# A change to a kernel

A Trainium2 kernel in raw Bass. Each change is traced through the code before it is run; then its result is given, and at the end why.

## The inputs

From the reference program:

~~~python
kernel_name = 'mk_decoder_preln_d1_seqx_r4_24f6f0'
~~~

The reference program's inputs, by name, type and shape:

~~~text
x: float32 [2, 1024, 256]
ctx_1024: float32 [2, 77, 256]
L0_attn_qkv_w: float32 [256, 768]
L0_attn_qkv_b: float32 [768]
L0_attn_out_w: float32 [256, 256]
L0_attn_out_b: float32 [256]
L0_attn_g_attn: float32 [256]
L0_attn_b_attn: float32 [256]
L0_attn_g1: float32 [256]
L0_attn_b1: float32 [256]
L0_attn_g2: float32 [256]
L0_attn_b2: float32 [256]
L0_attn_w_ctx: float32 [256, 256]
L0_attn_w_x: float32 [256, 256]
L0_attn_b_inl: float32 [256]
L0_attn_ff_w1: float32 [256, 1024]
L0_attn_ff_b1: float32 [1024]
L0_attn_ff_w2: float32 [1024, 256]
L0_attn_ff_b2: float32 [256]
L0_xattn_Wq: float32 [256, 256]
L0_xattn_bq: float32 [256]
L0_xattn_Wk: float32 [256, 256]
L0_xattn_bk: float32 [256]
L0_xattn_Wv: float32 [256, 256]
L0_xattn_bv: float32 [256]
L0_xattn_Wo: float32 [256, 256]
L0_xattn_bo: float32 [256]
L0_ffn_W_in: float32 [2040, 256]
L0_ffn_b_in: float32 [2040]
L0_ffn_W_out: float32 [256, 2040]
~~~

## The kernel

This version passes the check below. Parts that the changes do not touch are left out, as marked.

~~~python
from contextlib import ExitStack
import concourse.bass as bass
from concourse import mybir
F32 = mybir.dt.float32
F32R = mybir.dt.float32r
BF16 = mybir.dt.bfloat16
ALU = mybir.AluOpType
ACT = mybir.ActivationFunctionType
AX_X = mybir.AxisListType.X
P = 128
BATCH, SEQ, D = 2, 1024, 256
TOK = BATCH * SEQ
KT = D // P
CH = 512
NCH = TOK // CH
# ... lines 16 to 18 left out
CTXP = 78
FF = 1024
FT = FF // P
NITER, DT = 8, 0.1
WPIECE = (KT * FF + FT * D) // NITER
# ... lines 24 to 27 left out
WT = 2 * P * KT + 2 * D
XQUADS = BATCH * KT * 2
XROWS = 3 * 2 * HD
CK = BATCH * CTXP
# ... lines 32 to 36 left out
for _name, _n in [("bqk", 4), ("g_attn", 2), ("b_attn", 2), ("bo", 2), ("g1", 2), ("b1", 2), ("binl", 2),
                  ("g2", 2), ("b2", 2), ("ffb1", FT), ("ffb2", 2), ("xbq", 2), ("xbk", 2), ("xbo", 2),
# ... lines 39 to 42 left out
QUADS = HT // 4
ITS = KT * BATCH
def layer(nc, a, out_t):
    r3 = nc.dram_tensor("r3", (ITS, HT, SEQ), F32).ap()
    xr3 = nc.dram_tensor("xr3", (BATCH * KT, HT, SEQ), F32).ap()
    ctx = ExitStack()
    with ctx:
        def sb(name, shape, dt=F32, stack=ctx):
            return stack.enter_context(nc.sbuf_tensor(name, shape, dt))
# ... lines 52 to 55 left out
        def sem(name):
            return ctx.enter_context(nc.semaphore(name))
        psum = ctx.enter_context(nc.psum_tensor("psum", [P, 8, CH], F32))
        pflat = psum[:].rearrange("p b n -> p (b n)")
        def bank(i, n=CH):
            return psum[:, i, 0:n]
# ... lines 62 to 69 left out
        vbias = sb("vbias", [P, D])
        b1_scaled = sb("b1_scaled", [P, KT])
        res = sb("res", [P, KT, TOK])
        nrm, nrm_lo = with_low("nrm", [P, KT, TOK])
        stage = sb("stage", [P, QUADS, SEQ])
# ... lines 75 to 82 left out
        w3 = sb("w3", [P, KT, 3 * D], F32, s_w3)
        def v_(name, i=0, rows=P):
            at = VEC[name][0] + i
            return vec[0:rows, at:at + 1]
# ... lines 87 to 105 left out
        wx4 = sb("wx4", [P, KT, 4 * D])
        sel = sb("sel", [P, 2 * P], BF16)
        xk2 = sb("xk2", [P, 2, KT, 4, CK], F32R)
        xvq = sb("xvq", [P, BATCH, KT * P // HD, 32])
        xsums = sb("xsums", [P, BATCH * KT, SEQ // HD])
        xrecip = sb("xrecip", [P, BATCH * KT, SEQ // HD])
# ... lines 112 to 121 left out
        ctx_t = early[:, 0, 0:KT * CK].rearrange("p (k n) -> p k n", k=KT)
        xk_hi = early[:, 0, KT * CK:2 * KT * CK].rearrange("p (k n) -> p k n", k=KT)
        xk_lo = early[:, 0, 2 * KT * CK:3 * KT * CK].rearrange("p (k n) -> p k n", k=KT)
        xvbias = early[:, 1, 0:D]
        sel_f = early[:, 1, D:2 * D]
        wx01 = early[:, 1, 2 * D:4 * D].rearrange("p (k n) -> p k n", k=KT)
# ... lines 128 to 136 left out
        xq_b = [None] * BATCH
# ... lines 138 to 153 left out
        quot_b = [sb(f"quot_b{b}", [P, 2, KT, SEQ], F32, s_late) for b in range(BATCH)]
# ... lines 155 to 160 left out
        wff, wff_lo = with_low("wff", [P, KT * FF + FT * D])
        wff_hi = sb("wff_hi", [P, KT * FF + FT * D])
        tree_hi = sb("tree_hi", [P, 2, KT, CH])
        xk_raw = stage[:].rearrange("p h n -> p (h n)")[:, 0:KT * 4 * CK]\
# ... lines 165 to 171 left out
        class Norm:
            total, mean, d_ready, sq, sqs, var, sd, rs, bc = [
                sem(f"ln_{s}") for s in ("total", "mean", "d_ready", "sq", "sqs", "var", "sd", "rs", "bc")]
            def __init__(self, at, src, ready, per, d, bank, signals, gain=None, plus=0,
                         scratch=scratch):
                self.src, self.ready, self.per, self.plus, self.d = src, ready, per, plus, d
                self.bank, self.gain, self.scratch = bank, gain, scratch
                self.at = at * NCH
                self.out, self.scaled, self.hi = [sem(f"ln{at + 1}_{n}") if n in signals else None
                                                  for n in ("out", "scaled", "hi")]
            def square(self, c):
                return self.scratch[:, :, c % 2 * CH:(c % 2 + 1) * CH]
            def sum_of(self, what, c):
                return self.scratch[:, what, (2 + c % 2) * CH:(3 + c % 2) * CH]
        res1, res2, res4, res5 = sem("res1"), sem("res2"), sem("res4"), sem("res5")
# ... lines 187 to 193 stand in the diff
            sem(n) for n in ("rs2", "r1sq", "v2", "sd2", "xl_ready", "b1_set")]
        qk_ps, qk_hi, qk_raw, qk_lo, v_ps, v_done, keys_one = [
            sem(n) for n in ("qk_ps", "qk_hi", "qk_raw", "qk_lo", "v_ps", "v_done", "keys_one")]
        mx_ps, mx_free, mx_row, mx_turned, mx_neg = [
            sem(n) for n in ("mx_ps", "mx_free", "mx_row", "mx_turned", "mx_neg")]
# ... lines 199 to 202 left out
        num_in = [[sem(f"num_in{b}{i}") for i in range(2)] for b in range(BATCH)]
        rec, rec_st = sem("rec"), sem("rec_st")
        den_in = [sem(f"den_in{b}") for b in range(BATCH)]
        xq_ps, xq_hi_s, xq_free, xk_ps, xk_hi_s, xk_free, xv_ps, xv_done = [
            sem(n) for n in ("xq_ps", "xq_hi_s", "xq_free", "xk_ps", "xk_hi_s", "xk_free", "xv_ps", "xv_done")]
# ... lines 208 to 214 left out
        y_ready, z_ps, u_ready, lag_ready, c_ps, c_ready, z_set = [
            sem(n) for n in ("y_ready", "z_ps", "u_ready", "lag_ready", "c_ps", "c_ready", "z_set")]
# ... lines 217 to 269 left out
        def skewed(*stages, chunks=NCH):
            for step in range(chunks + max(lag for _, lag in stages)):
                for stage, lag in stages:
                    if 0 <= step - lag < chunks:
                        stage(step - lag)
# ... lines 275 to 293 left out
        by_batch = [range(b * NCH // BATCH, (b + 1) * NCH // BATCH) for b in range(BATCH)]
# ... lines 295 to 298 left out
        UNITS = 2 * NCH
        def unit_at(u):
            return slice((u // 2) * CH, (u // 2 + 1) * CH)
        def state(n):
            return (nrm, act_u)[n % 2]
        def ff1_bank(m):
            return (2, 3, 0, 1)[m % 4]
        def piece(i):
            return slice(i * WPIECE, (i + 1) * WPIECE)
        def pieces_in(n):
# ... lines 309 to 314 stand in the diff
            return xq_b[c // 2][:, part, m, c % 2 * CH:(c % 2 + 1) * CH]
        def xq_bank(c):
            return (6, 7, 7, 7)[c]
        def slot_of(n, i):
# ... lines 319 to 346 left out
        def _(sp):
            for c in range(NCH):
                if c == 1:
                    sp.wait_ge(c_in, 16 * 4)
                sp.dma_start(nrm[:, :, c * CH:(c + 1) * CH], a["xT"][:, :, c * CH:(c + 1) * CH]).then_inc(x_in[c], 16)
# ... lines 352 to 377 left out
            def pack_self(n):
                b, m, qd = place(n)
                sp.wait_ge(o_done, 2 * n + 2)
                sp.dma_start(sums[64 * qd:64 * qd + 64, 2 * b + m, :], stage[HD:P:32, qd, :]).then_inc(sum_in[qd], 16)
                for h in range(4):
                    sp.dma_start(nrm[64 * qd + HD * h:64 * qd + HD * h + HD, m, b * SEQ:(b + 1) * SEQ],
                                 stage[32 * h:32 * h + HD, qd, :]).then_inc(num_in[b][qd], 16)
# ... lines 385 to 425 left out
            for t, n in ((wx4[:], "wx4"), (ctx_t, "ctxT"), (sel_f, "sel"), (xvbias, "xvbias")):
# ... lines 427 to 430 left out
            for r in range(3):
                for pair in range(4):
                    rows = slice(32 * pair, 32 * pair + 32)
                    sp.dma_start(xk_raw[32 * r:32 * r + 32, :, pair, :], (xk_lo if r == 1 else xk_hi)[rows])\
# ... lines 435 to 456 left out
            def pack_values(n):
                b, m, qd = cross(n)
                sp.wait_ge(xo_done, 2 * n + 2)
                for h in range(4):
                    sp.dma_start(quot_b[b][64 * qd + HD * h:64 * qd + HD * h + HD, 0, m, :],
                                 stage[32 * h:32 * h + HD, qd, :]).then_inc(xnum_in[qd], 16)
# ... lines 463 to 492 left out
            for c in range(NCH):
                sp.wait_ge(tree_out, c + 2)
                sp.dma_start(out_t[:, :, c * CH:(c + 1) * CH], res[:, :, c * CH:(c + 1) * CH]).then_inc(out_st, 16)
            sp.wait_ge(out_st, 16 * NCH)
        @block.gpsimd
        def _(pool):
# ... lines 499 to 546 left out
            pool.tensor_scalar(wx01[:], w3[:, :, 2 * D:3 * D], DT * DT, None, ALU.mult).then_inc(wx01_ready, 1)
# ... lines 548 to 559 left out
            for c in range(NCH):
                pool.wait_ge(ln3.d_ready, 2 * (ln3.at + c) + 2)
                for m in range(KT):
                    pool.tensor_tensor(res[:, m, cols_of(c)], res[:, m, cols_of(c)], x0[:, m, cols_of(c)], ALU.add)\
                        .then_inc(x0_added, 1)
            pool.wait_ge(xk_hi_s, KT)
            pool.wait_ge(c_ps, UNITS)
            for h in range(P // HD):
                ins = pool.tensor_scalar(kbd[:, h, :].rearrange("p (k n) -> p k n", k=KT), xk_hi, v_("hmask", h),
# ... lines 569 to 572 left out
            for j in range(2):
                ins = pool.tensor_scalar(xk2[0:XROWS + 2, j].rearrange("p m s n -> p (m s) n"),
                                         xk_raw[0:XROWS + 2].rearrange("p m s n -> p (m s) n"),
                                         v_("jmask", j, XROWS + 2), None, ALU.mult)
            ins.then_inc(xkeys, 1)
            pool.wait_ge(xkeys, 2)
            def pack_sums(n):
                b, m, qd = cross(n)
                pool.wait_ge(xo_done, 2 * n + 2)
                pool.dma_start(xsums[64 * qd:64 * qd + 64, 2 * b + m, :], stage[HD:P:32, qd, :]).then_inc(xsum_in[qd], 16)
# ... lines 583 to 607 left out
        def _(act):
# ... lines 609 to 612 left out
            def square(L):
                def chunk(c):
                    act.wait_ge(L.d_ready, 2 * (L.at + c) + 2)
                    if L.at + c >= 2:
                        act.wait_ge(L.sqs, L.at + c - 1)
                    act.activation(L.square(c), L.d[:, :, cols_of(c)], ACT.Square).then_inc(L.sq, 1)
                return chunk
            def deviation(L):
                def chunk(c):
                    act.wait_ge(L.var, L.at + c + 1)
                    if L.at + c >= 2:
                        act.wait_ge(L.rs, L.at + c - 1)
                    act.activation(sd[:, c % 2, 0, :], bank(L.bank(c), TPC), ACT.Sqrt, bias=v_("eps"))\
                        .then_inc(L.sd, 1)
                return chunk
            def second_deviation(c):
                act.wait_ge(v2, c + 1)
                act.activation(sd[:, c % 2, 1, :], sd[:, c % 2, 1, :], ACT.Sqrt, bias=v_("eps")).then_inc(sd2, 1)
            def first_bias(c):
                for k in range(KT):
                    act.wait_ge(ln1.scaled, 2 * c + k + 1)
                    act.activation(nrm[:, k, cols_of(c)], nrm[:, k, cols_of(c)], ACT.Identity, bias=v_("b_attn", k))\
                        .then_inc(ln1.out, 1)
            def qk_high(c, t):
# ... lines 637 to 641 left out
                act.activation(nat_hi[:, t, at].bitcast(F32R), qk_bank(c, t), ACT.Identity, bias=v_("bqk", t))\
                    .then_inc(qk_hi, 1)
                act.activation(nat_lo[:, t, at].bitcast(F32), qk_bank(c, t), ACT.Identity, bias=v_("bqk", t))\
# ... lines 645 to 651 left out
            square(ln1)(0)
            deviation(ln1)(0)
            square(ln1)(1)
            second_deviation(0)
            deviation(ln1)(1)
            second_deviation(1)
            first_bias(0)
            square(ln1)(2)
            qk_high(0, 2)
            first_bias(1)
            deviation(ln1)(2)
            qk_high(0, 0)
            square(ln1)(3)
# ... lines 665 to 668 left out
            deviation(ln1)(3)
# ... lines 670 to 677 left out
            def read_out(n, c):
# ... lines 679 to 684 left out
                act.activation(stage[:, qd, c * CH:(c + 1) * CH], bank(4), ACT.Copy).then_inc(o_done, 1)
            for n in range(XQUADS):
                for s, (c, kt, q0, diag, first, last) in enumerate(self_steps):
                    g = n * SSTEPS + s
                    for p in range(2):
                        act.wait_ge(st_ps, 2 * g + p + 1)
                        act.activation(prob[:, s % 2, p, :, q0:CH], psum[:, 2 * p:2 * p + 2, q0:CH], ACT.Exp, scale=SCALE)\
# ... lines 692 to 698 left out
                if n == 4:
                    act.wait_ge(qk_ps, len(QK_TILES))
                    for i, w in enumerate(("wo", "wctx", "wx")):
                        act.dma_start(w3[:, :, i * D:(i + 1) * D], a[w]).then_inc(w_out3, 16)
            read_out(XQUADS - 1, 1)
            def attention_out(c):
                for m in range(KT):
                    act.wait_ge(op_ps, 2 * c + m + 1)
                    act.activation(attn_o[:, m, cols_of(c)], bank(2 * (c % 2) + m), ACT.Identity, bias=v_("bo", m))\
                        .then_inc(ctx_ready, 1)
            def first_state(c):
                for k in range(KT):
                    act.wait_ge(b1_set, 1)
                    act.wait_ge(ln2.scaled, 2 * c + k + 1)
                    act.activation(nrm[:, k, cols_of(c)], nrm[:, k, cols_of(c)], ACT.Identity,
                                   bias=b1_scaled[:, k:k + 1], scale=1 / (DT * DT)).then_inc(y_ready, 1)
            def context_term(c):
                act.wait_ge(c_ps, 2 * c + 2)
                act.wait_ge(res1, c + 1)
                for m in range(KT):
                    act.activation(attn_o[:, m, cols_of(c)], bank(2 * c + m), ACT.Identity, bias=v_("binl", m))\
                        .then_inc(c_ready, 1)
            skewed((first_state, 5), (context_term, 6), (deviation(ln2), 3), (square(ln2), 2), (attention_out, 0))
            def drive(n, u):
                act.wait_ge(z_ps, UNITS * n + 2 * (u // 2) + 2)
                if n > 0:
                    act.wait_ge(lag_ready, UNITS * (n - 1) + u + 1)
                if n == 0:
                    act.activation(state(n + 1)[:, u % 2, unit_at(u)], bank(u), ACT.Tanh, bias=v_("binl", u % 2))\
                        .then_inc(u_ready, 1)
                else:
                    act.activation(state(n + 1)[:, u % 2, unit_at(u)], bank(u), ACT.Tanh).then_inc(u_ready, 1)
            def set_context(n, u):
                act.wait_ge(u_ready, UNITS * n + u + 1)
                act.activation(bank(u), attn_o[:, u % 2, unit_at(u)], ACT.Copy).then_inc(z_set, 1)
            for n in range(NITER):
                for c in range(NCH):
                    for u in (2 * c, 2 * c + 1):
                        drive(n, u)
                    if n < NITER - 1:
                        for u in (2 * c, 2 * c + 1):
                            set_context(n, u)
                    if n == NITER - 1 and c == 2:
                        square(ln3)(0)
                if n == 0:
                    act.wait_ge(wff_in, 16)
                for i in pieces_in(n):
                    act.activation(rounded(wff_hi[:, piece(i)]), wff[:, piece(i)], ACT.Copy).then_inc(wff_h, 1)
            def third_high(c):
                for k in range(KT):
                    act.wait_ge(ln3.scaled, 2 * c + k + 1)
                    act.activation(rounded(nrm_hi[:, c, k, :]), nrm[:, k, cols_of(c)], ACT.Identity,
                                   bias=v_("b2", k)).then_inc(ln3.hi, 1)
# ... lines 752 to 765 stand in the diff
                act.wait_ge(xq_ps, 2 * c + m + 1)
                act.wait_ge(x0_added, 2 * NCH)
                act.activation(rounded(xq_part(c, m, 0)), bank(xq_bank(c)), ACT.Identity, bias=v_("xbq", m))\
                    .then_inc(xq_hi_s, 1)
            for c in range(NCH):
                norm, nc = norm_beside(c)
                for m in range(FT + 1):
                    if m < FT:
                        act.wait_ge(ff1_ps, FT * c + m + 1)
                        if m == 0:
                            act.wait_ge(ff2_ps, c + 1)
                        act.activation(hid[:, m, :], bank(ff1_bank(m)), ACT.Gelu, bias=v_("ffb1", m)).then_inc(gelu, 1)
# ... lines 778 to 784 stand in the diff
                deviation(norm)(nc)
                if c == 2:
                    xq_high(0, 0)
                    xq_high(0, 1)
# ... lines 789 to 798 stand in the diff
                    if g >= 2:
                        act.wait_ge(xpv_ps, g - 1)
                    act.activation(xprob[0:CTX, g % 2, p, :, :], psum[0:CTX, 2 * p:2 * p + 2, :], ACT.Exp, scale=SCALE)\
                        .then_inc(xprob_ready, 1)
            def cross_out(g):
# ... lines 804 to 808 left out
                act.activation(stage[:, n % 2, g % 2 * CH:(g % 2 + 1) * CH], bank(4), ACT.Copy).then_inc(xo_done, 1)
            xq_high(2, 0)
            for g in range(2 * XQUADS):
# ... lines 812 to 816 left out
                if g == 1:
                    square(ln4)(3)
                if g == 2:
                    deviation(ln4)(3)
                if g in (4, 5):
                    xq_high(3, g - 4)
                if g in (13, 14):
                    square(ln5)(g - 13)
            deviation(ln5)(0)
            cross_out(2 * XQUADS - 1)
            deviation(ln5)(1)
            def tree_high(c):
# ... lines 829 to 831 left out
                act.activation(rounded(tree_hi[:, c % 2]), nrm[:, :, cols_of(c)], ACT.Copy).then_inc(ln5.hi, 1)
# ... lines 833 to 848 left out
            def last_norm(g):
                if g == 6:
                    square(ln5)(2)
                if g == 8:
                    deviation(ln5)(2)
                if g == 11:
                    tree_high(2)
                if g == 12:
                    square(ln5)(3)
                if g == 14:
                    deviation(ln5)(3)
# ... lines 860 to 863 left out
        def _(dve):
            def total(L):
                def chunk(c):
                    dve.wait_ge(*((x_in[c], 16) if L.ready is None else (L.ready, L.per * (c + 1) + L.plus)))
                    if L.at + c >= 2:
                        dve.wait_ge(L.mean, L.at + c - 1)
                    dve.tensor_tensor(L.sum_of(0, c), L.src[:, 0, cols_of(c)], L.src[:, 1, cols_of(c)], ALU.add)\
                        .then_inc(L.total, 1)
                return chunk
            def center(L):
                def chunk(c):
                    dve.wait_ge(L.mean, L.at + c + 1)
                    for k in range(KT):
                        dve.tensor_tensor(L.d[:, k, cols_of(c)], L.src[:, k, cols_of(c)], bank(L.bank(c)), ALU.subtract)\
                            .then_inc(L.d_ready, 1)
                return chunk
            def total_squares(L):
                def chunk(c):
                    dve.wait_ge(L.sq, L.at + c + 1)
                    if L.at + c >= 2:
                        dve.wait_ge(L.var, L.at + c - 1)
                    dve.tensor_tensor(L.sum_of(1, c), L.square(c)[:, 0], L.square(c)[:, 1], ALU.add).then_inc(L.sqs, 1)
                return chunk
            def invert(L):
                def chunk(c):
                    dve.wait_ge(L.sd, L.at + c + 1)
                    if L.at + c >= 2:
                        dve.wait_ge(L.bc, L.at + c - 1)
                    dve.reciprocal(rs[:, c % 2, 0, :], sd[:, c % 2, 0, :]).then_inc(L.rs, 1)
                return chunk
            def scale(L):
                def chunk(c):
                    dve.wait_ge(L.bc, L.at + c + 1)
                    for k in range(KT):
                        at, r = nrm[:, k, cols_of(c)], bank(L.bank(c))
                        if L.gain:
                            dve.scalar_tensor_tensor(at, at, v_(L.gain, k), r, ALU.mult, ALU.mult).then_inc(L.scaled, 1)
                        else:
                            dve.tensor_tensor(at, at, r, ALU.mult).then_inc(L.out, 1)
                return chunk
# ... lines 904 to 919 left out
            def scale_twice(c):
                dve.wait_ge(ln1.bc, c + 1)
                for k in range(KT):
                    at = res[:, k, cols_of(c)]
                    dve.tensor_tensor(at, at, bank(ln1.bank(c)), ALU.mult).then_inc(rs2, 1)
                dve.wait_ge(rs2, 2 * c + 2)
                for k in range(KT):
                    dve.scalar_tensor_tensor(nrm[:, k, cols_of(c)], res[:, k, cols_of(c)], v_("g_attn", k), bank(4),
                                             ALU.mult, ALU.mult).then_inc(ln1.scaled, 1)
# ... lines 929 to 951 left out
            def normalize(c):
# ... lines 953 to 956 left out
                num = nrm[:, :, cols_of(c)]
                dve.tensor_tensor(num, num, den[:, KT * b:KT * b + KT, at], ALU.mult).then_inc(attn_ready, 1)
            total(ln1)(0)
            center(ln1)(0)
            total(ln1)(1)
            total_squares(ln1)(0)
            center(ln1)(1)
            invert_first(0)
            total_squares(ln1)(1)
            invert_second(0)
            invert_first(1)
            total(ln1)(2)
            scale_twice(0)
            invert_second(1)
            center(ln1)(2)
            scale_twice(1)
            total_squares(ln1)(2)
            total(ln1)(3)
            invert_first(2)
            center(ln1)(3)
            dve.wait_ge(consts, 1)
            for u in range(SUNITS):
                maximum(0, u)
                if u == 1:
                    invert_second(2)
                    total_squares(ln1)(3)
# ... lines 983 to 1012 left out
            def add_attention(c):
                dve.wait_ge(ctx_ready, 2 * c + 2)
                at = cols_of(c)
                dve.tensor_tensor(res[:, :, at], attn_o[:, :, at], res[:, :, at], ALU.add).then_inc(res1, 1)
            skewed((normalize_late, 0), (scale(ln2), 5), (invert(ln2), 4), (total_squares(ln2), 3), (center(ln2), 2),
                   (add_attention, 1), (total(ln2), 1))
            def add_state(c):
                for m in range(KT):
                    dve.wait_ge(y_ready, UNITS * NITER + 2 * c + m + 1)
                    at = res[:, m, cols_of(c)]
                    dve.scalar_tensor_tensor(at, nrm[:, m, cols_of(c)], DT * DT, at, ALU.mult, ALU.add).then_inc(res2, 1)
            def third_low(c):
                for k in range(KT):
                    dve.wait_ge(ln3.hi, 2 * c + k + 1)
                    dve.scalar_tensor_tensor(rounded(nrm_lo[:, k, cols_of(c)]), nrm[:, k, cols_of(c)], v_("b2", k),
                                             nrm_hi[:, c, k, :], ALU.add, ALU.subtract).then_inc(ln3.out, 1)
            def advance(n, u):
                now, nxt = state(n)[:, u % 2, unit_at(u)], state(n + 1)[:, u % 2, unit_at(u)]
                dve.wait_ge(u_ready, UNITS * n + u + 1)
                if n == 0:
                    dve.scalar_tensor_tensor(nxt, now, 1 - DT * DT, nxt, ALU.mult, ALU.add).then_inc(y_ready, 1)
                else:
                    dve.wait_ge(lag_ready, UNITS * (n - 1) + u + 1)
                    dve.scalar_tensor_tensor(nxt, lag[:, u % 2, unit_at(u)], DT - 1, nxt, ALU.mult, ALU.add)\
                        .then_inc(y_ready, 1)
            def look_back(n, u):
                dve.wait_ge(y_ready, UNITS * (n + 1) + u + 1)
                dve.scalar_tensor_tensor(lag[:, u % 2, unit_at(u)], state(n + 1)[:, u % 2, unit_at(u)],
                                         -(2 - DT - DT * DT) / (1 - DT), state(n)[:, u % 2, unit_at(u)],
                                         ALU.mult, ALU.add).then_inc(lag_ready, 1)
            def split_low(i):
                dve.wait_ge(wff_h, i + 1)
                dve.tensor_tensor(rounded(wff_lo[:, piece(i)]), wff[:, piece(i)], wff_hi[:, piece(i)], ALU.subtract)\
                    .then_inc(wff_l, 1)
# ... lines 1047 to 1053 stand in the diff
                    dve.wait_ge(zeros_set, 5)
                    dve.tensor_tensor(xvq[0:CTX, b, :, 0:HD], bank(6 + b, D)[0:CTX].rearrange("p (h d) -> p h d", d=HD),
                                      xvbias[0:CTX, :].rearrange("p (h d) -> p h d", d=HD), ALU.add).then_inc(xv_done, 1)
            for n in range(NITER - 1):
                for c in range(NCH):
# ... lines 1059 to 1064 left out
            last = NITER - 1
            for c in range(NCH):
                if c == 2:
                    center(ln3)(0)
                if c == 3:
                    total_squares(ln3)(0)
                for u in (2 * c, 2 * c + 1):
                    advance(last, u)
                if c < 2:
                    add_state(c)
                    total(ln3)(c)
            center(ln3)(1)
            invert(ln3)(0)
# ... lines 1078 to 1088 stand in the diff
                dve.scalar_tensor_tensor(rounded(xq_part(c, m, 1)), bank(xq_bank(c)), v_("xbq", m),
                                         xq_part(c, m, 0), ALU.add, ALU.subtract).then_inc(xq_free, 1)
            def cross_max(n, i):
                at = slot_of(n, i)
                dve.wait_ge(xmx_ps, at + 1)
                dve.tensor_reduce(xrow_max[:, n % 2, :].rearrange("q (j p i) -> q p j i", j=2, p=2)[:, :, :, i],
                                  bank(slot_bank(at), 4 * CTXP).rearrange("q (p j k) -> q p j k", p=2, j=2),
# ... lines 1096 to 1100 left out
                    dve.wait_ge(xq2_in[(n - 2) % 3], q_loaded(n - 2))
                dve.tensor_scalar(neg_max[:, n % 2, :], bank(slot_bank(at), P)[0:32], -1.0, None, ALU.mult)\
                    .then_inc(xmx_free, 1)
            for c in range(NCH):
                norm, nc = norm_beside(c)
# ... lines 1106 to 1120 stand in the diff
                invert(norm)(nc)
# ... lines 1122 to 1135 stand in the diff
                if c == 3:
                    for i in range(8):
                        cross_max(0, i)
                    cross_max(1, 0)
                    cross_neg(0)
# ... lines 1141 to 1144 left out
                for m in range(KT):
                    at = res[:, m, cols_of(c)]
                    dve.scalar_tensor_tensor(at, bank(4 + m), v_("ffb2", m), at, ALU.add, ALU.add).then_inc(res4, 1)
            def add_cross(c, m):
                dve.wait_ge(xo_ps, 2 * c + m + 1)
                at = res[:, m, cols_of(c)]
                dve.scalar_tensor_tensor(at, bank(xo_bank(c, m)), v_("xbo", m), at, ALU.add, ALU.add).then_inc(res5, 1)
# ... lines 1152 to 1162 left out
            def tree_low(c):
                dve.wait_ge(ln5.hi, c + 1)
                at = cols_of(c)
                dve.tensor_tensor(rounded(nrm_lo[:, :, at]), nrm[:, :, at], tree_hi[:, c % 2], ALU.subtract)\
                    .then_inc(ln5.scaled, 1)
            cross_neg(1)
            total(ln4)(3)
            xq_low(2, 0)
            for g in range(2 * XQUADS):
# ... lines 1172 to 1174 left out
                if g == 4:
                    scale(ln4)(3)
# ... lines 1177 to 1181 left out
                if g == 1:
                    center(ln4)(3)
                if g == 2:
                    total_squares(ln4)(3)
                if g == 3:
                    invert(ln4)(3)
# ... lines 1188 to 1196 left out
                if g == 12:
                    normalize_cross(1)
                    add_cross(0, 1)
                    total(ln5)(0)
                    add_cross(1, 0)
                if g == 13:
                    center(ln5)(0)
                    add_cross(1, 1)
                    total(ln5)(1)
                if g == 14:
                    total_squares(ln5)(0)
                    center(ln5)(1)
                if g == 15:
                    total_squares(ln5)(1)
            invert(ln5)(0)
            scale(ln5)(0)
            tree_low(0)
            invert(ln5)(1)
            scale(ln5)(1)
# ... lines 1216 to 1225 left out
            def mask(st):
# ... lines 1227 to 1230 left out
                dve.scalar_tensor_tensor(masked[:, st.buf], psum[:, 4:6, :], 0.0, silu[:, st.buf],
# ... lines 1232 to 1235 left out
            def add_out(st):
# ... lines 1237 to 1239 left out
                dve.tensor_tensor(res[:, :, st.at], psum[:, 6:8, :], res[:, :, st.at], ALU.add).then_inc(tree_out, 1)
            def last_norm(g):
# ... lines 1242 to 1247 left out
                if g == 4:
                    add_cross(3, 0)
                    total(ln5)(2)
                if g == 5:
                    add_cross(3, 1)
                    total(ln5)(3)
                if g == 6:
                    center(ln5)(2)
                if g == 7:
                    total_squares(ln5)(2)
                if g == 9:
                    invert(ln5)(2)
                if g == 10:
                    scale(ln5)(2)
                if g == 11:
                    tree_low(2)
                if g == 12:
                    center(ln5)(3)
                if g == 13:
                    total_squares(ln5)(3)
                if g == 15:
                    invert(ln5)(3)
                if g == 16:
                    scale(ln5)(3)
# ... lines 1272 to 1275 left out
        def _(pe):
            pe.wait_ge(c_in, 64)
            def mean(L):
                def chunk(c):
                    pe.wait_ge(L.total, L.at + c + 1)
                    pe.matmul(bank(L.bank(c)), mean_w[:], L.sum_of(0, c), start=True, stop=True).then_inc(L.mean, 1)
                return chunk
            def variance(L):
                def chunk(c):
                    pe.wait_ge(L.sqs, L.at + c + 1)
                    for t in range(TPC):
                        mm = pe.matmul(bank(L.bank(c))[:, t:t + 1], L.sum_of(1, c)[:, t * P:(t + 1) * P],
                                       mean_w[:, 0:1], start=True, stop=True)
                    mm.then_inc(L.var, 1)
                return chunk
            def spread_out(L):
                def chunk(c):
                    pe.wait_ge(L.rs, L.at + c + 1)
                    if L is ln1 and c >= 1:
                        pe.wait_ge(L.scaled, 2 * c)
                    for i in range(2 if L is ln1 else 1):
                        for t in range(TPC):
                            mm = pe.matmul(bank((L.bank(c), 4)[i])[:, t * P:(t + 1) * P],
                                           rs[:, c % 2, i, t:t + 1].to_broadcast([P, P]), ident[:],
                                           start=True, stop=True)
                    mm.then_inc(L.bc, 1)
                return chunk
            def qk_projection(c, t):
# ... lines 1304 to 1310 left out
                for k in range(KT):
                    mm = pe.matmul(qk_bank(c, t), w3[:, k, t * P:(t + 1) * P], nrm[:, k, cols_of(c)],
                                   start=k == 0, stop=k == 1)
                mm.then_inc(qk_ps, 1)
            def values_of(u):
# ... lines 1316 to 1318 left out
                for t in range(2):
                    for k in range(KT):
                        at = (2 * u + t) * P
                        mm = pe.matmul(bank(2 + u % 2)[:, t * D:(t + 1) * D], nrm[:, k, at:at + P],
                                       w3[:, k, 2 * D:3 * D], start=k == 0, stop=k == 1)
# ... lines 1324 to 1362 left out
            def weigh(n, s):
# ... lines 1364 to 1373 left out
                for h in range(4):
                    mm = pe.matmul(psum[32 * h:32 * h + 32, 4, q0:CH], vq[:, qd, kt, h, :],
# ... lines 1376 to 1383 left out
            mean(ln1)(0)
            mean(ln1)(1)
            variance(ln1)(0)
            variance(ln1)(1)
            spread_out(ln1)(0)
            mean(ln1)(2)
            spread_out(ln1)(1)
            qk_projection(0, 2)
            qk_projection(0, 0)
            variance(ln1)(2)
            qk_projection(0, 3)
            mean(ln1)(3)
# ... lines 1396 to 1400 left out
            spread_out(ln1)(2)
            variance(ln1)(3)
# ... lines 1403 to 1406 left out
            for u in range(6, SUNITS):
                unit(0, u)
                if u == 9:
                    spread_out(ln1)(3)
# ... lines 1411 to 1450 left out
            def context_part(c):
                if c < 2:
                    pe.wait_ge(ctx_ready, 2 * c + 6)
                else:
                    pe.wait_ge(ln2.scaled, 2 * (c + 1))
                for m in range(KT):
                    for k in range(KT):
                        mm = pe.matmul(bank(2 * c + m), w3[:, k, D + m * P:D + (m + 1) * P], attn_o[:, k, cols_of(c)],
                                       start=k == 0, stop=k == 1)
                    mm.then_inc(c_ps, 1)
            skewed((project(w3, 0, nrm, attn_ready, 1, op_ps, lambda c: 2 * (c % 2), ctx_ready), 0),
                   (spread_out(ln2), 4), (variance(ln2), 3), (mean(ln2), 1), (context_part, 5))
            pe.wait_ge(wx01_ready, 1)
            def xq_projection(c, m):
                pe.wait_ge(ln4.out, 2 * c + 2)
                pe.wait_ge(xq_free, 2 * c + m)
                for k in range(KT):
                    mm = pe.matmul(bank(xq_bank(c)), wx4[:, k, m * P:(m + 1) * P], nrm[:, k, cols_of(c)],
                                   start=k == 0, stop=k == 1)
                mm.then_inc(xq_ps, 1)
            def cross_unit(n, i):
# ... lines 1472 to 1479 left out
                pe.matmul(bank(slot_bank(at), 4 * CTXP).rearrange("q (h k) -> q h k", h=4),
                          rounded(xq_b[b][:, 0, m, i * P:(i + 1) * P]),
                          kbd[:, 4 * qd:4 * qd + 4, m * CK + b * CTXP:m * CK + (b + 1) * CTXP],
# ... lines 1483 to 1487 left out
            def cross_scores(g, p):
# ... lines 1489 to 1494 left out
                for j in range(2):
                    mm = pe.matmul(psum[0:CTX, 2 * p + j, :], xk2[0:XROWS + 2, j, m, 2 * qd + p, b * CTXP:b * CTXP + CTX],
                                   xq2[0:XROWS + 2, n % 3, p, s * CH:(s + 1) * CH], start=True, stop=True)
                mm.then_inc(xst_ps, 1)
            def cross_weigh(g):
# ... lines 1500 to 1504 left out
                for h in range(4):
                    mm = pe.matmul(psum[32 * h:32 * h + 32, 4, :], xvq[0:CTX, b, 8 * m + 4 * qd + h, :],
                                   xprob[0:CTX, g % 2, h // 2, h % 2, :], start=True, stop=True)
                mm.then_inc(xpv_ps, 1)
            def cross_project(c, m):
# ... lines 1510 to 1512 left out
                for k in range(KT):
                    mm = pe.matmul(bank(xo_bank(c, m)), wx4[:, k, 3 * D + m * P:3 * D + (m + 1) * P],
                                   quot_b[c // 2][:, 0, k, c % 2 * CH:(c % 2 + 1) * CH], start=k == 0, stop=k == 1)
                mm.then_inc(xo_ps, 1)
            def advance(n, c):
                pe.wait_ge(y_ready, UNITS * n + 2 * c + 2)
                if n == 0:
                    pe.wait_ge(c_ready, 2 * c + 2)
                else:
                    pe.wait_ge(z_set, UNITS * (n - 1) + 2 * c + 2)
                for m in range(KT):
                    for k in range(KT):
                        mm = pe.matmul(bank(2 * c + m), wx01[:, k, m * P:(m + 1) * P], state(n)[:, k, cols_of(c)],
                                       start=False, stop=k == 1, skip_group_check=True)
                    mm.then_inc(z_ps, 1)
# ... lines 1528 to 1552 stand in the diff
                        cross_unit(0, i)
                if k == 4:
                    cross_unit(0, 6)
                    cross_unit(0, 7)
                    cross_unit(1, 0)
# ... lines 1558 to 1560 left out
                    for i in {5: (1, 2), 6: (3, 4, 5), 7: (6, 7)}[k]:
                        cross_unit(1, i)
            pe.wait_ge(wff_l, NITER)
            for c in range(NCH):
                norm, nc = norm_beside(c)
# ... lines 1566 to 1573 stand in the diff
                                   nrm_lo[:, k, cols_of(c)], k == 0, k == KT - 1)
# ... lines 1575 to 1586 stand in the diff
                    for m in range(KT):
# ... lines 1588 to 1605 stand in the diff
            for g in range(2 * XQUADS):
                n, s = g // 2, g % 2
                if s == 0:
                    pe.wait_ge(xq2_in[n % 3], q_loaded(n))
                    if 2 <= n + 1 < XQUADS:
# ... lines 1611 to 1625 left out
                if g == 1:
                    pe.wait_ge(xq_free, 6)
                    mean(ln4)(3)
                if g == 2:
                    variance(ln4)(3)
                if g == 3:
                    spread_out(ln4)(3)
# ... lines 1633 to 1643 left out
                if g == 13:
                    mean(ln5)(0)
                    pe.wait_ge(res5, 2)
                    cross_project(1, 1)
                if g == 14:
                    variance(ln5)(0)
                    pe.wait_ge(res5, 3)
                    mean(ln5)(1)
                if g == 15:
                    variance(ln5)(1)
            cross_weigh(2 * XQUADS - 1)
            spread_out(ln5)(0)
            spread_out(ln5)(1)
            pe.wait_ge(xkeys, 1)
            def logits(st):
                if st.tree == 0:
                    pe.wait_ge(ln5.scaled, st.chunk + 1)
                if st.chunk == 0:
                    pe.wait_ge(wt_l, st.tree + 1)
                hi, lo = hi_of(st.tree), lo_of(st.tree)
                for half in range(2):
                    if 2 * st.g + half >= 3:
                        pe.wait_ge(silu_ready, 2 * st.g + half - 2)
                    for k in range(KT):
                        o = k * 2 * P + half * P
                        mm = three(pe, bank(logit_bank(st.g, half)), hi[:, o:o + P], lo[:, o:o + P],
# ... lines 1670 to 1682 left out
            def outputs(st):
# ... lines 1684 to 1686 left out
                hi, lo = hi_of(st.tree), lo_of(st.tree)
                for m in range(KT):
                    for half in range(2):
                        o = 2 * P * KT + half * D + m * P
                        mm = three(pe, bank(6 + m), hi[:, o:o + P], lo[:, o:o + P],
# ... lines 1692 to 1694 left out
            def last_norm(g):
# ... lines 1696 to 1703 left out
                if g == 6:
                    pe.wait_ge(res5, 2 * NCH)
                    mean(ln5)(2)
                if g == 8:
                    variance(ln5)(2)
                if g == 10:
                    spread_out(ln5)(2)
                if g == 12:
                    pe.wait_ge(ln5.out, 6)
                    mean(ln5)(3)
                if g == 14:
                    variance(ln5)(3)
                if g == 16:
                    spread_out(ln5)(3)
            tree_steps(logits, counts, outputs, last_norm)
INS = ["xT", "vec", "ident", "causal", "mean_w", "wqkv", "vbias", "wo", "wctx", "wx", "wff", "wx4", "wt", "wtb",
       "sel", "ctxT", "xvbias"]
def kernel(**inp):
# ... lines 1722 to 1741 left out
    vec = {"bqk": cols(qkv_b[:2 * D]), "bo": cols(f[A + "out_b"]), "binl": cols(f[A + "b_inl"]),
           "ffb1": cols(f[A + "ff_b1"]), "ffb2": cols(f[A + "ff_b2"]), "xbq": cols(f[X + "bq"]),
           "xbk": cols(f[X + "bk"]), "xbo": cols(f[X + "bo"]),
# ... lines 1745 to 1748 left out
    for n in ("g_attn", "b_attn", "g1", "b1", "g2", "b2"):
        vec[n] = cols(f[A + n])
    win = f[T + "W_in"].reshape(TREES, NODES, KT, P).transpose(0, 3, 2, 1)
    wout = f[T + "W_out"].T.reshape(TREES, NODES, D)
# ... lines 1753 to 1757 left out
    wt[:, :INNER, 2 * P * KT:2 * P * KT + D], wt[:, :, 2 * P * KT + D:WT] = wout[:, :INNER], wout[:, INNER:]
    context = np.concatenate([f["ctx_1024"], f["ctx_1024"][:, -1:]], 1).reshape(BATCH * CTXP, D)
    q, k = np.arange(P)[:, None], np.arange(P)[None]
    arrays = {
        "xT": tiles(f["x"].reshape(TOK, D).T),
# ... lines 1763 to 1765 left out
        "mean_w": np.full((P, P), 1.0 / D, np.float32),
        "wqkv": tiles(f[A + "qkv_w"]),
        "vbias": np.tile(qkv_b[None, 2 * D:], (P, 1)),
        "wo": tiles(f[A + "out_w"]), "wctx": tiles(f[A + "w_ctx"]), "wx": tiles(f[A + "w_x"]),
        "wff": np.concatenate([tiles(f[A + n]).reshape(P, -1) for n in ("ff_w1", "ff_w2")], 1),
        "wx4": np.concatenate([tiles(f[X + n].T) for n in ("Wq", "Wk", "Wv", "Wo")], 2),
# ... lines 1772 to 1783 left out
    return np.ascontiguousarray(r.results[0]["out_t"].transpose(2, 1, 0).reshape(BATCH, SEQ, D))
~~~

## The check

Each version is built for the chip and then run in the instruction-level simulator with its race detector on. The run must end, and the outputs must be finite and agree with the reference within bounds. A version can fail by a data race, a semaphore race, a deadlock, NaN or inf, wrong values, a read of memory that it has not written, or a refusal by the build. The simulator fills memory that was never written with NaN and refuses most reads of bytes that still belong to an earlier tile.

## Change 1, to the kernel above

~~~diff
--- before.py
+++ after.py
@@ -187,7 +187,7 @@
         ln1 = Norm(0, nrm, None, 0, res, lambda c: c, ("out", "scaled"))
         ln2 = Norm(1, res, res1, 1, nrm, lambda c: (5, 6, 4, 7)[c], ("scaled",), "g1",
                    scratch=scratch2)
-        ln3 = Norm(2, res, res2, 2, nrm, lambda c: (0, 1, 6, 7)[c], ("out", "scaled", "hi"), "g2")
+        ln3 = Norm(2, res, res2, 2, nrm, lambda c: (0, 5, 6, 7)[c], ("out", "scaled", "hi"), "g2")
         ln4 = Norm(3, res, res4, 2, nrm, lambda c: 6 + c % 2, ("out",), plus=2)
         ln5 = Norm(4, res, res5, 2, nrm, lambda c: (7, 5, 3, 3)[c], ("out", "scaled", "hi"))
         rs2, r1sq, v2, sd2, xl_ready, b1_set = [
@@ -309,6 +309,8 @@
             return range(n, min(n + 1, NITER - 1)) if n != NITER - 2 else range(NITER - 2, NITER)
         def norm_beside(c):
             return (ln3, 2) if c == 0 else (ln4, c - 1)
+        def context_bank(m):
+            return psum[:, 4, m * D:m * D + BATCH * CTXP]
         def cross(n):
             return n // 4, n // 2 % 2, n % 2
         def xq_part(c, m, part):
@@ -752,14 +754,13 @@
             def context_keys():
                 for m in range(KT):
                     act.wait_ge(xk_ps, m + 1)
-                    act.activation(xk_hi[:, m, :].bitcast(F32R), bank(4 + m, BATCH * CTXP), ACT.Identity,
+                    act.activation(xk_hi[:, m, :].bitcast(F32R), context_bank(m), ACT.Identity,
                                    bias=v_("xbk", m)).then_inc(xk_hi_s, 1)
             deviation(ln3)(0)
             square(ln3)(1)
             third_high(0)
+            context_keys()
             deviation(ln3)(1)
-            third_high(1)
-            context_keys()
             act.sem_inc(gelu, 4)
             act.sem_inc(ff2_ps, 1)
             def xq_high(c, m):
@@ -778,7 +779,11 @@
                     if m > 0:
                         act.wait_ge(gelu, FT * c + m + 4)
                         act.activation(rounded(hid_hi[:, m - 1, :]), hid[:, m - 1, :], ACT.Copy).then_inc(hid_h, 1)
-                    if m == 3:
+                    if m == 4 and c == 0:
+                        third_high(1)
+                    if m == 3 and c == 1:
+                        third_high(3)
+                    if m == (5, 5, 3, 3)[c]:
                         square(norm)(nc)
                     if m == 5 and c == 3:
                         xq_high(1, 0)
@@ -789,10 +794,9 @@
                 if c == 3:
                     xq_high(1, 1)
                 if c == 0:
+                    square(ln3)(3)
                     third_high(2)
-                    square(ln3)(3)
                     deviation(ln3)(3)
-                    third_high(3)
             def cross_exp(g):
                 for p in range(2):
                     act.wait_ge(xst_ps, 2 * g + p + 1)
@@ -1047,7 +1051,7 @@
             def context_values():
                 for m in range(KT):
                     dve.wait_ge(xk_hi_s, m + 1)
-                    dve.scalar_tensor_tensor(xk_lo[:, m, :].bitcast(F32R), bank(4 + m, BATCH * CTXP), v_("xbk", m),
+                    dve.scalar_tensor_tensor(xk_lo[:, m, :].bitcast(F32R), context_bank(m), v_("xbk", m),
                                              xk_hi[:, m, :], ALU.add, ALU.subtract).then_inc(xk_free, 1)
                 for b in range(BATCH):
                     dve.wait_ge(xv_ps, b + 1)
@@ -1078,11 +1082,8 @@
             scale(ln3)(0)
             total_squares(ln3)(1)
             third_low(0)
-            invert(ln3)(1)
-            scale(ln3)(1)
             dve.wait_ge(w_late, 16 * 4)
             context_values()
-            third_low(1)
             dve.sem_inc(res4, 2)
             def xq_low(c, m):
                 dve.wait_ge(xq_hi_s, 2 * c + m + 1)
@@ -1106,15 +1107,20 @@
                 if c == 0:
                     add_state(2)
                 total(norm)(nc)
-                if c == 1:
-                    third_low(3)
+                if c == 0:
+                    invert(ln3)(1)
+                    add_state(3)
+                    total(ln3)(3)
+                    scale(ln3)(1)
                 for m in range(FT):
                     dve.wait_ge(hid_h, FT * c + m + 1)
                     dve.tensor_tensor(rounded(hid_lo[:, m, :]), hid[:, m, :], hid_hi[:, m, :], ALU.subtract)\
                         .then_inc(hid_l, 1)
-                    if m == 1:
+                    if m == (2, 2, 1, 1)[c]:
                         center(norm)(nc)
-                    if m == 4:
+                    if m == 3 and c < 2:
+                        third_low((1, 3)[c])
+                    if m == (5, 5, 4, 4)[c]:
                         total_squares(norm)(nc)
                     if m == 5 and c == 3:
                         xq_low(1, 0)
@@ -1122,14 +1128,13 @@
                 if c == 3:
                     xq_low(1, 1)
                 if c == 0:
-                    add_state(3)
-                    total(ln3)(3)
+                    center(ln3)(3)
                 scale(norm)(nc)
                 if c == 0:
-                    center(ln3)(3)
+                    total_squares(ln3)(3)
                     third_low(2)
-                    for stage in (total_squares, invert, scale):
-                        stage(ln3)(3)
+                    invert(ln3)(3)
+                    scale(ln3)(3)
                 if c == 2:
                     xq_low(0, 0)
                     xq_low(0, 1)
@@ -1528,25 +1533,24 @@
             for n in range(NITER):
                 for c in range(NCH):
                     advance(n, c)
-                    if n == NITER - 1 and c >= 2:
-                        mean(ln3)(c - 2)
+                    if n == NITER - 1 and c == 2:
+                        mean(ln3)(0)
+            pe.wait_ge(u_ready, UNITS * NITER - 2)
+            mean(ln3)(1)
             variance(ln3)(0)
             pe.wait_ge(w_late, 16 * 4)
-            pe.wait_ge(u_ready, UNITS * NITER - 2)
             for m in range(KT):
                 for k in range(KT):
-                    mm = pe.matmul(bank(4 + m, BATCH * CTXP), wx4[:, k, D + m * P:D + (m + 1) * P], ctx_t[:, k, :],
+                    mm = pe.matmul(context_bank(m), wx4[:, k, D + m * P:D + (m + 1) * P], ctx_t[:, k, :],
                                    start=k == 0, stop=k == 1)
                 mm.then_inc(xk_ps, 1)
             spread_out(ln3)(0)
-            variance(ln3)(1)
             pe.wait_ge(u_ready, UNITS * NITER)
             for b in range(BATCH):
                 for k in range(KT):
                     mm = pe.matmul(bank(6 + b, D)[0:CTX], ctx_t[:, k, b * CTXP:b * CTXP + CTX], wx4[:, k, 2 * D:3 * D],
                                    start=k == 0, stop=k == 1)
                 mm.then_inc(xv_ps, 1)
-            spread_out(ln3)(1)
             def beside_last(k):
                 if k in (2, 3):
                     for i in range(3 * k - 6, 3 * k - 3):
@@ -1566,8 +1570,6 @@
                 pe.wait_ge(ln3.out, 2 * c + 2)
                 for m in range(FT):
                     pe.wait_ge(gelu, FT * c + m + 1)
-                    if c == 0 and m == 3:
-                        pe.wait_ge(ln3.scaled, 4)
                     for k in range(KT):
                         at = slice(k * FF + m * P, k * FF + (m + 1) * P)
                         mm = three(pe, bank(ff1_bank(m)), wff_hi[:, at], wff_lo[:, at], nrm_hi[:, c, k, :],
@@ -1575,12 +1577,17 @@
                     mm.then_inc(ff1_ps, 1)
                     if m == 3 and c == 3:
                         xq_projection(1, 0)
-                    if m == 1:
+                    if c == 0 and m == 0:
+                        variance(ln3)(1)
+                    if c == 0 and m == 2:
+                        spread_out(ln3)(1)
+                    if m == (4, 3, 1, 1)[c]:
                         if c == 0:
                             pe.wait_ge(xv_done, 2)
                         mean(norm)(nc)
                 if c == 0:
                     pe.wait_ge(xk_free, 2)
+                    pe.wait_ge(ln3.scaled, 4)
                 pe.wait_ge(res4, 2 * c + 2)
                 for k in range(FT):
                     pe.wait_ge(hid_l, FT * c + k + 1)
@@ -1588,18 +1595,20 @@
                         at = slice(KT * FF + k * D + m * P, KT * FF + k * D + (m + 1) * P)
                         mm = three(pe, bank(4 + m), wff_hi[:, at], wff_lo[:, at], hid_hi[:, k, :], hid_lo[:, k, :],
                                    k == 0, k == FT - 1)
-                    if k == 0:
+                    if c == 0 and k == 0:
+                        mean(ln3)(3)
+                    if k == (1, 1, 0, 0)[c]:
                         variance(norm)(nc)
                     if k == 1 and c == 3:
                         xq_projection(1, 1)
-                    if k == 2:
+                    if k == (3, 3, 2, 2)[c]:
                         spread_out(norm)(nc)
                     if c == 2 and k in (3, 5):
                         xq_projection(0, (k - 3) // 2)
                     if c == 3:
                         beside_last(k)
-                    if c == 0 and k in (3, 5, 7):
-                        (mean, variance, spread_out)[(k - 3) // 2](ln3)(3)
+                    if c == 0 and k in (5, 7):
+                        (variance, spread_out)[(k - 5) // 2](ln3)(3)
                 mm.then_inc(ff2_ps, 1)
             xq_projection(2, 0)
             cross_turn(1)
~~~

### Trace

1. Hunks in order.
- H1: `ln3` bank for chunk 1 moves from 1 to 5.
- H2: new `context_bank(m)`, bank 4, columns `m*256 .. m*256+156`.
- H3: ACT `context_keys` reads `context_bank`, runs before `deviation(ln3)(1)`; `third_high(1)` leaves the prologue.
- H4: ACT feed-forward loop gets `third_high(1)` (c=0, m=4), `third_high(3)` (c=1, m=3); `square(norm)` at m=(5,5,3,3).
- H5: ACT tail of c=0: `square(ln3)(3)`, `third_high(2)`, `deviation(ln3)(3)`.
- H6: DVE `context_values` reads `context_bank`.
- H7: DVE prologue drops `invert(ln3)(1)`, `scale(ln3)(1)`, `third_low(1)`.
- H8: DVE head of c=0 gets `invert(1)`, `add_state(3)`, `total(3)`, `scale(1)`; `center`, `total_squares`, `third_low(1/3)` move inside the m loop.
- H9: DVE tail of c=0 reordered.
- H10: PE `mean(ln3)(1)` goes behind `u_ready >= 62`; keys go to `context_bank`; `variance(ln3)(1)` and `spread_out(ln3)(1)` leave.
- H11-13: PE places them at c=0, m=0 and m=2; the `ln3.scaled, 4` wait moves before the second layer; `mean(ln3)(3)` at k=0; other stages shift.

2. `context_bank`. 156 columns fit in 256; both pieces lie in bank 4, fp32, legal for PE, ACT and DVE. Group m=1 has `start=True` after group m=0 has ended. The Trainium skill, PSUM — Partial Sum Buffer, states that such a start clears bits over the bank but keeps data, so the m=0 keys survive. Bank 4 is free: `u_ready >= 62` covers the Tanh of u=0..5 at n=7 (value 56+u+1).

3. Is bank 4 touched by two engines at once? PE issues group m=0 (`xk_ps` to 1) and then group m=1 into bank 4 with no wait between. ACT does `act.wait_ge(xk_ps, m + 1)`, so for m=0 it reads `psum[:, 4, 0:156]` after `xk_ps >= 1` only. Nothing orders that read against the PE write of `psum[:, 4, 256:412]`, on the same 128 partitions. Before the change the two pieces were banks 4 and 5. The same skill page states that two engines on one bank and quadrant collide even on disjoint columns, reads against reads included, and that guards go by bank. ACT's earlier waits: `third_high(0)` waits on `ln3.scaled >= 1, 2`; `scale(ln3)(0)` waits on `bc >= 9`, raised by `spread_out(ln3)(0)`, which PE issues after both key groups; matmuls complete in program order per that page. Since `context_keys()` follows `third_high(0)` on ACT, the PE write is complete. This pair closes.

4. ACT against DVE on bank 4. ACT m=0 reads columns 0..156 and raises `xk_hi_s` to 1; ACT m=1 then reads columns 256..412. DVE `context_values` m=0 does `dve.wait_ge(xk_hi_s, m + 1)`, value 1, and reads `context_bank(0)`. DVE reaches it after `third_low(0)`, whose waits `ln3.hi >= 1, 2` come from `third_high(0)`, before `context_keys`. `w_late` is a DMA count. So DVE's read of bank 4 starts when ACT's first read ends, exactly when ACT's second read of bank 4 runs. No printed wait orders them; the bytes are disjoint but the bank and all four quadrants are shared. Formerly these were bank 4 (DVE) and bank 5 (ACT). This is an unordered ScalarE-read with VectorE-read on one bank.

5. Is the overlap shifted by DVE being late? DVE `third_low(0)` k=1 begins after `ln3.hi = 2`, taking 512 elements, while ACT runs key m=0 over 156 elements. Timing may place DVE's read near or after ACT's m=1 read, but no semaphore chain does, so the pair stays unordered on every schedule.

6. Bank 5 for `ln3` chunk 1. `mean(ln3)(1)` follows `u_ready >= 62`, which covers the Tanh of u=5. `center(1)` waits `mean >= 10`; `variance(1)` waits `sqs >= 10`, through square and `d_ready >= 20`; `deviation(1)` waits `var >= 10`; `spread_out(1)` waits `rs >= 10`; `scale(1)` waits `bc >= 10`. The second layer writes `bank(4 + m)` after the moved `pe.wait_ge(ln3.scaled, 4)` and `xk_free, 2`. Bank 1 is no longer an `ln3` bank, so removing the wait at m=3 costs nothing.

7. Deadlock in the prologue? DVE at c=3 of the last step runs `total_squares(ln3)(0)`, `advance(7, 6/7)`, then `center(1)` needing `mean(1)`; PE needs `u_ready >= 62` from ACT. ACT runs `square(ln3)(0)` after drives 4, 5, so 62 is reached first. PE `u_ready >= 64` follows. ACT `deviation(1)` precedes `sem_inc(gelu, 4)`; PE m=0 waits `gelu >= 1` before its matmuls, and `variance(ln3)(1)` is issued after those matmuls. ACT order: `deviation(ln3)(1)` waits `var >= 10`, then `act.sem_inc(gelu, 4)`. PE order: `pe.wait_ge(gelu, FT * c + m + 1)` with c=0, m=0 needs `gelu >= 1`, then matmuls, then `variance(ln3)(1)`, the increment taking `var` to 10.

8. Following that cycle. `var` counts: ln1 gives 4, ln2 gives 4, `variance(ln3)(0)` gives 9. `deviation(ln3)(1)` needs `L.at + c + 1 = 8 + 1 + 1 = 10`. The tenth increment is `variance(ln3)(1)`, now behind `gelu >= 1`. The printed increments of `gelu` are `act.sem_inc(gelu, 4)` and the Gelu activations, all after `deviation(ln3)(1)` in ACT's program. The credit of 4 agrees with `act.wait_ge(gelu, FT * c + m + 4)`, so no earlier increment fits the count.

9. Does `sem_inc` pass the blocked wait? The line `act.wait_ge(L.var, 10)` stands on ACT's stream before it. The Trainium skill, Advanced Engine Details and Errata, describes engine instructions waiting on semaphores in a queue while the sequencer runs control instructions, so a wait attached to the Sqrt activation could let a sequencer increment go ahead. How the builder lowers `wait_ge` and `sem_inc` is not printed. By the printed program order, ACT waits for `var >= 10` before raising `gelu`, and PE waits for `gelu >= 1` before raising `var` to 10: a closed cycle, independent of timing.

10. Remaining places, briefly. At c=0, `third_high(1)` at m=4 needs `scaled >= 4` from `scale(1)`, behind `spread_out(1)` at PE m=2; PE m=4 needs `gelu >= 5`, available. `mean(ln3)(2)` then `mean(3)` keep count order 11, 12; `total(3)` waits `mean >= 10`. `center(3)`, `square(3)`, `total_squares(3)` follow `variance(2)` at k=1. These are never reached if step 9 holds.

11. Weighing. Two findings: the bank 4 overlap of step 4 and the cycle of steps 7 to 9. In time, the bank 4 reads come first: `context_keys` precedes `deviation(1)`, and DVE's `context_values` runs without the blocked increments. That overlap is two reads of disjoint bytes, and is reported only if the detector guards reads by bank. The cycle follows from printed order on every schedule and stops ACT and PE, with DVE stuck at `invert(ln3)(1)`. The forecast is a deadlock, with a bank conflict on bank 4 as the alternative.

Verdict before the run: it deadlocks (chance of passing: 7 in 100).

### Result

The version failed with a data race.

~~~text
PsumBankConflict: PSUM bank conflict (core 0): DVE READ(psum) and the earlier Activation READ(psum) both use PSUM bank 4, partitions 0-31, and nothing orders them: the earlier instruction is Activation instruction #443 and engine DVE is only synchronized with Activation instructions through #442.
Prior Instruction I-1927 : ACT Activation wait:S[xk_ps]>=2 out=[dt.float32r@early_set+468:[[2048, 128], [1, 156]]] in=[dt.float32@psum_set+2304:[[4096, 128], [1, 156]], dt.float32@vec_set+33:[[47, 128], [1, 1]], 1, 0] func=ActivationFunctionType.Identity  update:S[xk_hi_s]++1
Current Instruction I-3729 : DVE TensorScalarPtr wait:S[xk_hi_s]>=1 out=[dt.float32r@early_set+624:[[2048, 128], [1, 156]]] in=[dt.float32@psum_set+2048:[[4096, 128], [1, 156]], dt.float32@vec_set+32:[[47, 128], [1, 1]], dt.float32@early_set+312:[[2048, 128], [1, 156]]] op0=AluOpType.add reverse0=False op1=AluOpType.subtract reverse1=False apply_transpose=False is_tensor_scalar_addr=False is_scalar_tensor_tensor=True is_tensor_tensor_scan=False negate_second_output=False  update:S[xk_free]++1
~~~

## Trying a fix

Step 4 found it: ACT #443 reads bank 4 columns 256 to 411, while DVE's `xk_hi_s>=1` covers only #442. DVE must wait for KT. Steps 7 to 9 name a second fault: the `gelu` credit must precede `deviation(ln3)(1)`.

~~~diff
--- before.py
+++ after.py
@@ -761,7 +761,7 @@
             third_high(0)
             context_keys()
-            deviation(ln3)(1)
             act.sem_inc(gelu, 4)
             act.sem_inc(ff2_ps, 1)
+            deviation(ln3)(1)
             def xq_high(c, m):
                 act.wait_ge(xq_ps, 2 * c + m + 1)
@@ -1051,5 +1051,5 @@
             def context_values():
                 for m in range(KT):
-                    dve.wait_ge(xk_hi_s, m + 1)
+                    dve.wait_ge(xk_hi_s, KT)
                     dve.scalar_tensor_tensor(xk_lo[:, m, :].bitcast(F32R), context_bank(m), v_("xbk", m),
                                              xk_hi[:, m, :], ALU.add, ALU.subtract).then_inc(xk_free, 1)
~~~

Both ACT reads of bank 4 now finish before either DVE read, and they need nothing from `context_values`. With the credit first, PE passes m=0 and issues `variance(ln3)(1)`, which releases ACT; the first Gelu still follows. Bank 5 stays guarded by `ln3.scaled >= 4`. The counts keep their totals. The remaining risk is a further ordering fault in the moved norm stages or in left-out lines. Chance of passing: 77 in 100.

The patched version passed the check.

The run confirms that the patched version passes; the move of `deviation(ln3)(1)` was not tested alone, so the predicted cycle remains unproven, and nothing was run on a chip. The patch cures the bank conflict. It gives up the overlap of DVE's first key read with ACT's second. No other place to mend shows: ACT's `xk_ps` waits are covered through `third_high(0)`.

## Why change 1 failed

The deciding rule is in the Trainium skill, PSUM — Partial Sum Buffer: guards go by bank and quadrant, reads against reads included. Before the change, `bank(4 + m, BATCH * CTXP)` kept ACT's second read in another bank than DVE's first. By that page, on a chip colliding reads end with status 1004 and mostly wrong data, less for small footprints; how often these would overlap was not run.

The trace in hindsight. Step 4 found the pair, and step 5 rightly said that it "stays unordered on every schedule". Step 11 ranked it too low. It granted that "the bank 4 reads come first", then discounted them as "reported only if the detector guards reads by bank", although step 3 had already cited the rule for reads on disjoint columns.

The printed order settles which fault is met first. `context_keys()` stands before `deviation(ln3)(1)` on ACT, and `context_values()` before `invert(ln3)(1)` on DVE, so both reads execute whether or not the cycle closes.

The cycle of steps 7 to 9 closes only if `act.sem_inc(gelu, 4)` cannot run ahead of the wait before it. Step 9 noted that the lowering is not printed and then called the cycle closed all the same. No run tested it: the failing run stopped at the conflict, and the patched version had the credit moved as well.

To carry over. When two PSUM results are packed into one bank, a wait per piece may no longer suffice: check that any two accesses by different engines to the same quadrant of that bank, reads included, are ordered one way or the other. An unordered pair that does not stand behind a suspected wait cycle still executes, so the check can meet it before any hang is reported.
